# Decayed linear attention block followed by a routed top-4 expert layer

A Trainium2 kernel in raw Bass, and a series of changes to it. Each change is traced through the code, then its result is given.

The kernel first runs NB + 1 = 9 steps, one per batch row of 512 tokens and one to drain, which compute layer norms, the decayed linear attention and the router's top-4 picks. The Pool engine scatters each 128-row list, held in the ring of LISTS = 4 `list_row` buffers, into per-expert regions of `xlist`, with one indirect DMA per pick. A second loop then takes NT = 32 shared tiles and ROUTED routed tiles of 128 rows: PE fills `psG`, turns the activated halves into `psA` and fills `psY`, the Scalar engine evacuates `psA` into `aT` and `psY` into `y_sb`, and Vector splits values into fp16 pairs. The owner tables, computed once during the shared tiles, give the row offset and the expert of each routed tile, and Pool adds routed results into `acc` by accumulating DMAs. Each engine runs its own program, and only counted semaphores order one engine, or a DMA, against another.

## The inputs

The reference program's inputs, by name, type and shape:

~~~text
L0_attn_x: float32 [8, 512, 256]
L0_attn_w_qkv: float32 [256, 768]
L0_attn_w_out: float32 [256, 256]
L0_attn_decay_param: float32 [16]
L0_ffn_router_w: float32 [32, 256]
L0_ffn_router_b: float32 [32]
L0_ffn_gate_w: float32 [32, 192, 256]
L0_ffn_up_w: float32 [32, 192, 256]
L0_ffn_down_w: float32 [32, 256, 192]
L0_ffn_shared_gate_w: float32 [192, 256]
L0_ffn_shared_up_w: float32 [192, 256]
L0_ffn_shared_down_w: float32 [256, 192]
~~~

## The kernel

This version passes the check below. Parts that the changes do not touch are left out, as marked.

~~~python
import concourse.bass as bass
from concourse import mybir
from contextlib import ExitStack
def moe_block(nc, x, w_qkv, w_out, decay_param, router_w, router_b, gate_w, up_w, down_w,
              shared_gate_w, shared_up_w, shared_down_w, w_late, out):
    f32, f16, i32, u32 = mybir.dt.float32, mybir.dt.float16, mybir.dt.int32, mybir.dt.uint32
    ALU = mybir.AluOpType
    ACT = mybir.ActivationFunctionType
    AX = mybir.AxisListType
    P = 128
    NB, S, H = x.shape
    T = NB * S
    NT = T // P
    TS = S // P
    HC = H // P
    HEADS = decay_param.shape[0]
    D = H // HEADS
    E, I, _ = gate_w.shape
    K = 4
    LN_EPS = 1e-5
    DEN_EPS = 1e-6
    IC = I - P
    GU = 2 * I
    GUW = HC * 2 * GU
    DNW = 4 * H
    EW = GUW + DNW
    NE = E + 1
    PREP = 3
    EARLY = PREP * NB
    ROUTED = T * K // P + E - 1
    TILES = NT + ROUTED
    ROUND = 4
    DEEP = 16
    XG = 7
    BATCH = 8
    LISTED = (ROUTED + BATCH - 1) // BATCH * BATCH
    CAP = T + P
    ROW = 2 * H + 32
    ID_AT, SHARE_AT, EXP_AT = 2 * H, 2 * H + 8, 2 * H + 16
    SCALE = 1.8
    xv = x.rearrange("b (j p) h -> b p j h", p=P)
    ctx = ExitStack()
    with ctx:
        def sb(name, shape, dt):
            return ctx.enter_context(nc.sbuf_tensor(name, shape, dt))
        def ps(name, shape, dt=f32):
            return ctx.enter_context(nc.psum_tensor(name, shape, dt))
        def sem(name):
            return ctx.enter_context(nc.semaphore(name))
        ACCS = 3
        xrow = nc.dram_tensor("xrow_scratch", [T, ROW // 2], f32, kind="Internal").ap()
        xlist = nc.dram_tensor("xlist_scratch", [E * CAP, ROW // 2], f32, kind="Internal").ap()
        acc = [nc.dram_tensor(f"acc{n}_scratch", [T + P, H], f32, kind="Internal").ap() for n in range(ACCS)]
# ... lines 54 to 57 left out
        pad_block = nc.dram_tensor("pad_scratch", [P, ROW // 2], f32, kind="Internal").ap()
# ... lines 59 to 61 left out
        W = sb("W", [P, NE * EW], f16)
        LATE = (NE - EARLY) * EW // 2
        late = W[:, EARLY * EW:NE * EW].bitcast(f32)
        ARENA = 8448
        arena = sb("arena", [P, ARENA], f32)[:, :]
        def carver(region, size):
            at = [0]
            def carve(words):
                a = at[0]
                at[0] += words
                assert at[0] <= size, (at[0], size)
                return region[:, a:at[0]]
            return carve
# ... lines 75 to 103 left out
        STAGES = 2
        PART_AT = [0, GU, 2 * GU, 2 * GU + 2 * H]
        PARTS = len(PART_AT) - 1
# ... lines 107 to 115 left out
        STAGED = PREP * (3 * H + HC * (I + IC))
# ... lines 117 to 154 left out
        LISTS = 4
# ... lines 156 to 170 left out
        rb_row = x1_sb[0:1, 3, 0:E]
        psT = [ps(f"psT{n}", [P, 512]) for n in range(3)]
        psK = ps("psK", [P, S])
        psQ = ps("psQ", [P, S])
        psV = ps("psV", [P, S])
        psD = ps("psD", [P, 2, S])
        psX = [psT[0][:, 0:H].bitcast(f16), psT[1][:, 0:H].bitcast(f16)]
        psG = [psK, psQ]
        psN = [psK, psQ]
        psA = [bank[:, 0:3 * P // 2].bitcast(f16) for bank in (psV, psT[2])]
        psY = [psD[:, 0, 0:H], psD[:, 1, 0:H]]
        consts_loaded = sem("consts_loaded")
        wattn_loaded = sem("wattn_loaded")
        x_loaded = [sem(f"x_loaded{n}") for n in range(2)]
        residual_loaded = sem("residual_loaded")
        wstage_loaded = [sem(f"wstage_loaded{q}") for q in range(PREP)]
# ... lines 187 to 226 left out
        ids_made, route_made = sem("ids_made"), sem("route_made")
        share_shifted, share_exp, share_done = sem("share_shifted"), sem("share_exp"), sem("share_done")
        exps_done, picks_made, taken_done, seen_done = sem("exps_done"), sem("picks_made"), sem("taken_done"), sem("seen_done")
        rank_ready, picks_ranked, rank_done, dest_done = sem("rank_ready"), sem("picks_ranked"), sem("rank_done"), sem("dest_done")
        pay_stored = sem("pay_stored")
        list_loaded = [sem(f"list_loaded{n}") for n in range(LISTS)]
        rows_listed = [sem(f"rows_listed{n}") for n in range(LISTS)]
        dump_stored, zeros_made, zeros_stored = sem("dump_stored"), sem("zeros_made"), sem("zeros_stored")
        chain = sem("chain")
        counts_ready, counts_kept, pads_made, pad_stored, pads_listed = sem("counts_ready"), sem("counts_kept"), sem("pads_made"), sem("pad_stored"), sem("pads_listed")
        owner_done, owner_turned, tables_done = sem("owner_done"), sem("owner_turned"), sem("tables_done")
        late_loaded = [[sem(f"late_loaded{n}_{p}") for p in range(PARTS)] for n in range(STAGES)]
        late_hi, late_lo = sem("late_hi"), sem("late_lo")
# ... lines 240 to 250 left out
        def shared_tile(t):
            return 0 <= t < NT
        def routed_tile(t):
            return NT <= t < TILES
        def a_tile(t):
            return 0 <= t < TILES
        def listed(j):
            return rows_listed[j % LISTS], 16 * K * (j // LISTS + 1)
        LIST_FROM = [0, 0, 0] + [4 + 13 * n for n in range(NB - 2)] + [89]
        FETCHED = [(LIST_FROM[b] + 7) // K for b in range(NB + 2)]
        PADDED = [E * max(b - 1, 0) // (NB - 2) for b in range(NB + 1)]
        def y_sent(t):
            if shared_tile(t):
                return y_kept[t % ROUND], 16 * (t // ROUND + 1)
            return y_stored[t % ROUND], 16 * ((t - NT) // ROUND + 1)
        class Step:
            def __init__(self, b):
                self.b = b
                self.past, self.before, self.now, self.after = 2 <= b, 1 <= b <= NB, b < NB, b < NB - 1
        def steps(do):
            for b in range(NB + 1):
                do(Step(b))
        def wait_apart(eng, semaphore, value):
            eng.wait_ge(semaphore, value)
            nc.vector.memset(carrier[:, :], 0.0)
        BANK = {("prep", 0): 2, ("prep", 1): 0, ("prep", 2): 1, ("rank", 0): 2, ("prep", 3): 0, ("prep", 4): 1, ("prep", 5): 2,
                ("xn2", 0): 0, ("xn2", 1): 1, ("xn2", 2): 2, ("xn2", 3): 0, ("prep", 6): 2, ("prep", 7): 0, ("prep", 8): 1}
        ORDER = list(BANK)
        def bank_at(kind, n):
            return BANK[kind, n]
        def bank_of(kind, n):
            return psT[bank_at(kind, n)]
        def rank_bank(b):
            return psV if b < NB - 2 else bank_of("rank", 0)
        def evacuated(kind, n, b):
            if kind == "rank":
                return picks_ranked, b - 1
            if kind == "prep":
                return prep_lo, 9 * b + n + 1
            return xT2_ready, TS * (b - 1) + n + 1
        def there(kind, st):
            return {"rank": st.b >= NB, "prep": st.now, "xn2": st.before}[kind]
        def wait_bank(eng, kind, n, st):
            at = ORDER.index((kind, n))
            for b in range(st.b, -1, -1):
                for other in reversed(ORDER[:at] if b == st.b else ORDER):
                    if there(other[0], Step(b)) and bank_at(*other) == bank_at(kind, n):
                        eng.wait_ge(*evacuated(*other, b))
                        return
# ... lines 300 to 307 left out
        def staged(b):
            return 16 * 6 * (b + 1)
        LATE_N = NE - EARLY
        IN_LAST_PASS = STAGES * PARTS
        def late_part(t):
            k = t - 2 - (t - 2) // 4
            return divmod(IN_LAST_PASS + k, PARTS) if 2 <= t and t % 4 != 1 and IN_LAST_PASS + k < PARTS * LATE_N else None
        WS = 256.0
        @block.sync
        def _(sp):
            row_at = [[sp.alloc_register(f"row_at{half}_{n}") for n in range(BATCH)] for half in range(2)]
            row_of = [0] * TILES
            def rows_of(batch):
                sp.load(row_at[batch % 2], row_i[0:1, BATCH * batch:BATCH * (batch + 1)])
                for n, r in enumerate(row_at[batch % 2][0:ROUTED - BATCH * batch]):
                    row_of[NT + BATCH * batch + n] = sp.snap(r, min_val=0, max_val=E * CAP - P)
            def load_late(n, p):
                if n >= STAGES:
                    sp.wait_ge(late_lo, PARTS * (n - STAGES) + p + 1)
                sp.dma_start(stage[n % STAGES][p], w_late[n][:, PART_AT[p]:PART_AT[p + 1]]).then_inc(late_loaded[n % STAGES][p], 16)
            def load_tile(t):
                c = t % XG
                if t >= XG:
                    sp.wait_ge(x_turned, t - XG + 1)
                    if routed_tile(t - XG):
                        sp.wait_ge(share_picked, t - XG - NT + 1)
                if shared_tile(t):
                    sp.dma_start(xg_words[c][:, 0:H], xrow_tiles[t][:, 0:H]).then_inc(xg_loaded[c], 16)
                else:
                    if t == NT:
                        for j in range(NT - LISTS, NT):
                            sp.wait_ge(*listed(j))
                        sp.wait_ge(pads_listed, 16 * E)
                    if (t - NT) % BATCH == 0:
                        rows_of((t - NT) // BATCH)
                    sp.dma_start(xg_words[c], xlist[bass.ds(row_of[t], P)]).then_inc(xg_loaded[c], 16)
            sp.dma_start(x_sb[0], xv[0]).then_inc(x_loaded[0], 16)
            sp.dma_start(wqkv_sb, w_qkv.rearrange("(c p) n -> p c n", p=P)).then_inc(wattn_loaded, 16)
# ... lines 346 to 352 left out
            def store_payload(b):
                sp.wait_ge(ids_made, b + 1)
                sp.wait_ge(share_done, b + 1)
                sp.dma_start(xrow_v[b][:, :, H:ROW // 2], payload).then_inc(pay_stored, 16)
            FIRST = XG
            def load_list(j):
                if j >= LISTS:
                    sp.wait_ge(*listed(j - LISTS))
                if j == 0:
                    sp.wait_ge(pad_stored, 16)
                sp.wait_ge(xrow_stored, 16 * (j // TS + 1))
                sp.wait_ge(pay_stored, 16 * (j // TS + 1))
                sp.dma_start(list_row[j % LISTS][:, :], xrow_tiles[j]).then_inc(list_loaded[j % LISTS], 16)
            def step(st):
                b = st.b
# ... lines 368 to 413 left out
            AHEAD = XG - 1
            for t in range(TILES + ROUND):
# ... lines 416 to 424 left out
                if shared_tile(t - 3):
                    sp.wait_ge(y_done, t - 2)
                    sp.dma_start(acc1_tiles[t - 3], y_sb[(t - 3) % ROUND]).then_inc(y_kept[(t - 3) % ROUND], 16)
                if late_part(t - 2) and late_part(t - 2)[0] + STAGES < LATE_N:
                    n, p = late_part(t - 2)
                    load_late(n + STAGES, p)
            for c in range(ROUND):
                sp.wait_ge(*y_sent(TILES - ROUND + c))
            for b in range(NB):
                for n in range(ACCS):
# ... lines 435 to 439 left out
        def w_halves(e, part):
            off = 2 * part * GU if part < HC else GUW
            width = GU if part < HC else 2 * H
            return W[:, e * EW + off:e * EW + off + width], W[:, e * EW + off + width:e * EW + off + 2 * width], width
        @block.gpsimd
        def _(pool):
            nc.gpsimd.memset(ident32[:, :], 0.0).then_inc(setup_pool, 1)
            nc.gpsimd.memset(row_words, 0.0).then_inc(zeros_made, 1)
            nc.gpsimd.memset(headsel, 0.0).then_inc(setup_pool, 1)
            nc.gpsimd.memset(ones_row, 1.0).then_inc(consts_made, 1)
            nc.gpsimd.memset(mhalf[:, :], -0.5).then_inc(consts_made, 1)
            pool.wait_ge(setup_pool, 2)
            nc.gpsimd.affine_select(out=ident32[:, :], in_=ident32[:, :], compare_op=ALU.not_equal, fill=1.0,
                                    base=0, pattern=[[-1, P]], channel_multiplier=1).then_inc(consts_made, 1)
            hv = headsel.rearrange("p (h d) -> p h d", d=D)
            nc.gpsimd.affine_select(out=hv, in_=hv, compare_op=ALU.not_equal, fill=1.0,
                                    base=0, pattern=[[-1, HEADS], [0, D]], channel_multiplier=1).then_inc(consts_made, 1)
            pool.wait_ge(consts_made, 4)
            nc.gpsimd.tensor_copy(ident16[:, :], ident32[:, :]).then_inc(consts_made, 1)
            nc.gpsimd.iota(iota_i, [[1, E]], base=0, channel_multiplier=0).then_inc(setup_pool, 1)
            nc.gpsimd.iota(tiles_i[:, 0:2], [[P, 2]], base=0, channel_multiplier=1).then_inc(setup_pool, 1)
# ... lines 461 to 464 left out
            nc.gpsimd.memset(seen[0][:, :, :], 1 / TS).then_inc(route_made, 1)
            pool.wait_ge(setup_pool, 5)
            nc.gpsimd.tensor_copy(iota_e[:, :], iota_i).then_inc(route_made, 1)
            nc.gpsimd.tensor_copy(row[:, :], tiles_i[:, 0:2]).then_inc(route_made, 1)
            nc.gpsimd.affine_select(out=before[:, :], in_=before[:, :], compare_op=ALU.is_ge, fill=0.0,
                                    base=-1, pattern=[[1, P]], channel_multiplier=-1).then_inc(route_made, 1)
            nc.gpsimd.memset(pad_row, 0.0).then_inc(setup_pool, 1)
            pool.wait_ge(setup_pool, 6)
            nc.gpsimd.iota(pad_row[:, ID_AT // 2:ID_AT // 2 + 1].bitcast(i32), [[0, 1]], base=T, channel_multiplier=1).then_inc(pads_made, 1)
            def k_sum_product(b):
                pool.wait_ge(qphi_done, HC * b + 1)
                pool.wait_ge(ksum_done, HC * b + 1)
                nc.gpsimd.tensor_tensor(qks[0], qphi[0], ksum[0], ALU.mult).then_inc(qks_done, 1)
            def kv_sum_product(b, c):
                pool.wait_ge(kvsum_done, HC * b + c + 1)
                nc.gpsimd.tensor_tensor(kvsum[c], qphi[c], kvsum[c], ALU.mult).then_inc(qkv_done, 1)
            def root(n, b):
                pool.wait_ge(ln_vare[n], b + 1)
                if n == 0 and b >= 1:
                    pool.wait_ge(xn_ready, TS * b)
                nc.gpsimd.tensor_tensor(rstd[n][:, :], vare[n][:, :], mhalf[:, :], ALU.pow).then_inc(ln_rstd[n], 1)
                if n == 0:
                    pool.wait_ge(ln_less, b + 1)
                    pool.wait_ge(ln_rstd[0], b + 1)
                    nc.gpsimd.tensor_tensor(shift, less, rstd[0][:, :], ALU.mult).then_inc(ln_shift, 1)
            def list_rows(a, z):
                for n in range(a, z):
                    j = n // K
                    if n % K == 0:
                        pool.wait_ge(list_loaded[j % LISTS], 16 * (j // LISTS + 1))
                        pool.wait_ge(dest_done, j // TS + 1)
                    nc.gpsimd.indirect_dma_start(xlist[:, :], bass.IndirectOffsetOnAxis(ap=dest[:, n:n + 1], axis=0),
                                                 list_row[j % LISTS][:, :], None).then_inc(rows_listed[j % LISTS], 16)
            def number_rows(b):
                if b >= 1:
                    pool.wait_ge(pay_stored, 16 * b)
                nc.gpsimd.iota(ids, [[P, TS], [0, 1]], base=P * TS * b, channel_multiplier=1).then_inc(ids_made, 1)
            def step(st):
                b = st.b
                def list_some(a, z):
                    if b >= 2:
                        list_rows(min(LIST_FROM[b] + a, LIST_FROM[b + 1]), min(LIST_FROM[b] + z, LIST_FROM[b + 1]))
# ... lines 507 to 524 left out
                if st.now:
                    kv_sum_product(b, 1)
                list_some(12 if b >= 3 else 0, 20)
            root(0, 0)
            steps(step)
            number_rows(NB - 1)
            list_rows(LIST_FROM[NB + 1], K * NT)
            pool.wait_ge(x1_stored, 16 * NB)
            pool.wait_ge(dump_stored, 16 * 2)
            pool.wait_ge(zeros_stored, 16 * (NB + 1))
            for t in range(NT - ROUND, NT):
                pool.wait_ge(*y_sent(t))
            for t in range(NT, TILES):
                pool.wait_ge(token_copied, t - NT + 1)
                pool.wait_ge(y_done, t + 1)
                if t - ACCS >= NT:
                    pool.wait_ge(*y_sent(t - ACCS))
                nc.gpsimd.indirect_dma_start(acc[t % ACCS][:, :], bass.IndirectOffsetOnAxis(ap=token[:, (t - NT) % DEEP:(t - NT) % DEEP + 1], axis=0),
                                             y_sb[t % ROUND], None, compute_op=ALU.add).then_inc(y_stored[t % ROUND], 16)
        @block.scalar
        def _(act):
# ... lines 546 to 549 left out
            act.wait_ge(setup_mm, 1)
            nc.scalar.activation(decay[:, :], psT[0][:, 0:HC], ACT.Exp, scale=-1.0).then_inc(setup_act, 1)
            nc.scalar.activation(head_sums, psT[1][:, 0:P].rearrange("p (h d) -> p h d", d=D)[:, :, 0], ACT.Copy).then_inc(setup_act, 1)
            nc.scalar.activation(rb[:, :], psV[:, 0:E], ACT.Copy).then_inc(setup_act, 1)
            nc.scalar.activation(rwT[:, :, 0, :], psD[:, 0, 0:HC * E].rearrange("p (c e) -> p c e", c=HC), ACT.Copy).then_inc(setup_act, 1)
            nc.scalar.activation(minus16, ident32[:, :], ACT.Copy, scale=-1 / WS).then_inc(minus_made, 1)
            def act_tile(t):
                if t == 0:
# ... lines 558 to 570 left out
                if a_tile(t - 2):
# ... lines 572 to 576 left out
                    if routed_tile(t - 2):
                        act.wait_ge(share_picked, t - 2 - NT + 1)
                        nc.scalar.activation(y_sb[(t - 2) % ROUND], psY[t % 2], ACT.Copy, scale=share[:, (t - 2 - NT) % DEEP:(t - 2 - NT) % DEEP + 1]).then_inc(y_done, 1)
                    else:
                        nc.scalar.activation(y_sb[(t - 2) % ROUND], psY[t % 2], ACT.Copy, scale=1 / WS).then_inc(y_done, 1)
                if late_part(t):
                    if t == 2:
# ... lines 584 to 586 left out
            def late_high(n, p):
                act.wait_ge(late_loaded[n % STAGES][p], 16 * (n // STAGES + 1))
                hi, _, _ = w_halves(EARLY + n, p)
                nc.scalar.activation(hi, stage[n % STAGES][p], ACT.Copy, scale=WS).then_inc(late_hi, 1)
            def share_out(b):
                act.wait_ge(share_shifted, b + 1)
                nc.scalar.activation(shares, shares, ACT.Exp).then_inc(share_exp, 1)
            def norm_in(b):
                act.wait_ge(ln_shift, b + 1)
                if b >= 1:
                    act.wait_ge(xn_transposed, HC * b)
                for j in range(TS):
                    nc.scalar.activation(xn[:, j], x_sb[b % 2][:, j], ACT.Identity, bias=shift[:, j:j + 1], scale=rstd[0][:, j:j + 1]).then_inc(xn_ready, 1)
            def xn_out(b):
                for c in range(HC):
                    act.wait_ge(xn_transposed, HC * b + c + 1)
                    nc.scalar.activation(xnT[:, c, :], psN[c][:, :], ACT.Copy).then_inc(xnT_ready, 1)
            def rows_hi(b, h):
                act.wait_ge(xn2_ready, TS * b + 2 * h + 2)
                nc.scalar.activation(rows[:, 2 * h:2 * h + 2, 0:H], xn2[:, 2 * h:2 * h + 2], ACT.Copy).then_inc(hi_done, 1)
            def prep_high(b, n):
                act.wait_ge(prep_transposed, 9 * b + n + 1)
                dst, _, width = w_halves(PREP * b + n // 3, n % 3)
                nc.scalar.activation(dst, bank_of("prep", n)[:, 0:width], ACT.Copy, scale=WS).then_inc(prep_hi, 1)
            def prep_low(b, n):
                act.wait_ge(prep_less, 9 * b + n + 1)
                _, dst, width = w_halves(PREP * b + n // 3, n % 3)
                nc.scalar.activation(dst, bank_of("prep", n)[:, 0:width], ACT.Copy, scale=WS).then_inc(prep_lo, 1)
            def k_parts(b, c):
                act.wait_ge(k_ready, HC * b + c + 1)
                if b >= 1:
                    act.wait_ge(kvsum_done, HC * (b - 1) + c + 1)
                nc.scalar.activation(kv[c], psK[:, :], ACT.Exp)
                nc.scalar.activation(kphi[c], psK[:, :], ACT.Relu).then_inc(k_acted, 1)
            def q_parts(b, c):
                act.wait_ge(q_ready, HC * b + c + 1)
                if b >= 1:
                    act.wait_ge(qkv_done, HC * (b - 1) + c + 1)
                nc.scalar.activation(qks[c], psQ[:, :], ACT.Exp)
                nc.scalar.activation(qphi[c], psQ[:, :], ACT.Relu).then_inc(q_acted, 1)
            def step(st):
# ... lines 628 to 633 left out
                if st.before:
                    act.wait_ge(den_inverted, b)
                    nc.scalar.activation(attn_words.rearrange("p (n d) -> p n d", d=D), rden[:, :].unsqueeze(2).to_broadcast([P, TS * HEADS, D]), ACT.Copy).then_inc(rden_spread, 1)
                if st.now:
                    q_parts(b, 0)
# ... lines 639 to 684 left out
        def _(dve):
            def norm_stats(n, src, b):
# ... lines 687 to 693 left out
                wait_apart(dve, ln_aggr[n], TS * b + TS)
                nc.vector.tensor_scalar(vare[n][:, :], mv[n][:, :, 1], LN_EPS, None, ALU.add).then_inc(ln_vare[n], 1)
                if n == 0:
                    nc.vector.tensor_scalar(less, mv[0][:, :, 0], -1.0, None, ALU.mult).then_inc(ln_less, 1)
            dve.wait_ge(x_loaded[0], 16)
            norm_stats(0, x_sb[0], 0)
            dve.wait_ge(setup_act, 4)
            nc.vector.tensor_scalar(decay[:, :], decay[:, :], 1.0, None, ALU.add).then_inc(setup_dve, 1)
            nc.vector.tensor_tensor(rwT[:, :, 1, :], psD[:, 0, 0:HC * E].rearrange("p (c e) -> p c e", c=HC),
                                    rwT[:, :, 0, :], ALU.subtract).then_inc(setup_dve, 1)
# ... lines 704 to 706 left out
            dve.wait_ge(setup_dve, 3)
            def norm(n, dst, src, b, done):
                dve.wait_ge(ln_rstd[n], b + 1)
                for j in range(TS):
                    nc.vector.tensor_scalar(dst[:, j], src[:, j], mv[n][:, j, 0:1], rstd[n][:, j:j + 1],
                                            ALU.subtract, ALU.mult).then_inc(done, 1)
            def add_logits(b):
                dve.wait_ge(logits_ready, TS * b)
                nc.vector.tensor_tensor(logits[:, :, :], psD[:, 0, 0:TS * E].rearrange("p (j e) -> p j e", e=E),
                                        rb[:, :].unsqueeze(1).to_broadcast([P, TS, E]), ALU.add).then_inc(logits_done, 1)
            def invert(b):
                dve.wait_ge(den_ready, b)
                nc.vector.tensor_scalar(rden[:, :], psD[:, 0, 0:TS * HEADS], DEN_EPS, None, ALU.max).then_inc(den_clipped, 1)
                dve.wait_ge(den_clipped, b)
                nc.vector.reciprocal(rden[:, :], rden[:, :]).then_inc(den_inverted, 1)
            def split_rows(b):
                for h in range(2):
                    part = slice(2 * h, 2 * h + 2)
                    dve.wait_ge(hi_done, 2 * b + h + 1)
                    dve.wait_ge(xn2_ready, TS * b + 2 * h + 2)
                    nc.vector.tensor_tensor(rows[:, part, H:2 * H], xn2[:, part], rows[:, part, 0:H], ALU.subtract).then_inc(split_done, 1)
            def phi(b, c):
                n = HC * b + c
                dve.wait_ge(k_acted, n + 1)
                nc.vector.scalar_tensor_tensor(kphi[c], kv[c], 1.0, kphi[c], ALU.min, ALU.add).then_inc(kphi_done, 1)
                dve.wait_ge(q_acted, n + 1)
                nc.vector.scalar_tensor_tensor(qphi[c], qks[c], 1.0, qphi[c], ALU.min, ALU.add).then_inc(qphi_done, 1)
            def k_sum(b, c):
                n = HC * b + c
                dve.wait_ge(kphi_done, n + 1)
                nc.vector.tensor_tensor_scan(ksum[c], decay[:, c:c + 1].to_broadcast([P, S]), kphi[c], 0.0, ALU.mult, ALU.add).then_inc(ksum_done, 1)
            def k_times_v(b, c):
                dve.wait_ge(v_ready, HC * b + c + 1)
                if not (isinstance(b, int) and b == 0):
                    dve.wait_ge(attn_done, HC * b)
                nc.vector.tensor_tensor(kv[c], psV[:, :], kphi[c], ALU.mult).then_inc(kv_done, 1)
            def kv_sum(b, c):
                dve.wait_ge(kv_done, HC * b + c + 1)
                nc.vector.tensor_tensor_scan(kvsum[c], decay[:, c:c + 1].to_broadcast([P, S]), kv[c], 0.0, ALU.mult, ALU.add).then_inc(kvsum_done, 1)
            def step(st):
                b = st.b
# ... lines 748 to 752 left out
                if st.before:
                    for c in range(HC):
                        if c == 0:
                            dve.wait_ge(rden_turned, b)
                            dve.wait_ge(qkv_done, HC * b)
                        nc.vector.tensor_tensor(attnT[:, c, :], kvsum[c], psD[:, c, :], ALU.mult).then_inc(attn_done, 1)
                if st.past:
                    count_rows(b - 2)
# ... lines 761 to 783 left out
                    split_rows(b - 1)
                if st.now:
                    phi(b, 1)
                    k_sum(b, 1)
                    dve.wait_ge(ksum_done, HC * b + HC)
                    nc.vector.tensor_tensor(qks[1], qphi[1], ksum[1], ALU.mult).then_inc(qks_made, 1)
                    if st.before:
                        add_logits(b)
                    kv_sum(b, 0)
                    k_times_v(b, 1)
                    kv_sum(b, 1)
                    invert(b + 1)
                if b == NB:
                    for m in range(2, STAGES * PARTS):
                        late_low(*divmod(m, PARTS))
# ... lines 799 to 807 left out
            links = [0]
            def link(instruction):
                links[0] += 1
                instruction.then_inc(chain, 1)
                dve.wait_ge(chain, links[0])
            def choose(b):
                v = nc.vector
                if b >= 1:
                    dve.wait_ge(pay_stored, 16 * b)
                v.tensor_tensor(shares, top8[:, :, 0:K], top8[:, :, 0:1].to_broadcast([P, TS, K]), ALU.subtract).then_inc(share_shifted, 1)
                dve.wait_ge(topi_done, TS * (b + 1))
                v.tensor_copy(row_experts, idx8[:, :, 0:K]).then_inc(exps_done, 1)
            def count_rows(b):
                v = nc.vector
                dve.wait_ge(exps_done, b + 1)
                v.tensor_tensor(picks_v, iota_e[:, :].unsqueeze(1).unsqueeze(1).to_broadcast([P, TS, K, E]),
                                row_experts.unsqueeze(3).to_broadcast([P, TS, K, E]), ALU.is_equal).then_inc(picks_made, 1)
                dve.wait_ge(picks_made, b + 1)
                link(v.tensor_tensor(paired, picks_v[:, :, 0:2], picks_v[:, :, 2:K], ALU.add))
                v.tensor_tensor(taken[:, :, :], paired[:, :, 0], paired[:, :, 1], ALU.add).then_inc(taken_done, 1)
                dve.wait_ge(taken_done, b + 1)
                v.tensor_tensor(seen[(b + 1) % 2][:, :, :], seen[b % 2][:, :, :], taken[:, :, :], ALU.add).then_inc(seen_done, 1)
# ... lines 830 to 832 left out
            def rank_picks(b):
                v = nc.vector
                dve.wait_ge(rank_ready, b + 1)
                v.tensor_tensor(ranked_v, picks_v, rank_bank(b)[:, 0:TS * E].rearrange("p (j e) -> p j e", j=TS).unsqueeze(2).to_broadcast([P, TS, K, E]),
                                ALU.mult).then_inc(picks_ranked, 1)
                dve.wait_ge(picks_ranked, b + 1)
                v.tensor_reduce(rank[:, :], ranked.rearrange("p (n e) -> p n e", e=E), AX.X, ALU.add).then_inc(rank_done, 1)
# ... lines 840 to 849 left out
            def count_tiles():
                v = nc.vector
                dve.wait_ge(counts_ready, 1)
                v.tensor_copy(counts[:, :], psD[:, 0, 0:E]).then_inc(counts_kept, 1)
                dve.wait_ge(counts_kept, 1)
                link(v.tensor_scalar(tiles_i[:, :], counts[:, :], -1.0, None, ALU.add))
                link(v.tensor_scalar(tiles_i[:, :], tiles_i[:, :], P.bit_length() - 1, None, ALU.arith_shift_right))
            def end_tiles():
                v = nc.vector
                v.scalar_tensor_tensor(at_end[:, :], iota_e[:, :], float(CAP), counts[:, :], ALU.mult, ALU.add)
                link(v.tensor_copy(tiles[:, :], tiles_i[:, :]))
                link(v.tensor_tensor_scan(tile_end[:, :], one[:, :].to_broadcast([P, E]), tiles[:, :], 0.0, ALU.mult, ALU.add))
                link(v.scalar_tensor_tensor(at_end[:, :], tile_end[:, :], -float(P), at_end[:, :], ALU.mult, ALU.add))
                link(v.tensor_tensor(step_up[:, 0:E - 1], at_end[:, 1:E], at_end[:, 0:E - 1], ALU.subtract))
            def own_tiles(n):
                v = nc.vector
                link(v.tensor_scalar(ended[n][:, :], tile_end[:, :], row[:, n:n + 1], None, ALU.is_le, ALU.add, accum_out=owner[:, n:n + 1]))
                link(v.tensor_tensor(ended[n][:, 0:E - 1], ended[n][:, 0:E - 1], step_up[:, 0:E - 1], ALU.mult))
                link(v.tensor_reduce(first[:, n:n + 1], ended[n][:, 0:E - 1], AX.X, ALU.add))
            def place_tiles():
                v = nc.vector
                link(v.scalar_tensor_tensor(first[:, :], row[:, :], float(P), first[:, :], ALU.mult, ALU.add))
                link(v.tensor_scalar(first[:, :], first[:, :], at_end[:, 0:1], None, ALU.add))
                v.scalar_tensor_tensor(first_row[:, :], owner[:, :], float(E), first[:, :], ALU.is_lt, ALU.mult).then_inc(owner_done, 1)
            def tables_out():
                v = nc.vector
                dve.wait_ge(owner_turned, 1)
                link(v.tensor_copy(owner_all[:, :], psD[:, 0, 0:LISTED]))
                v.tensor_scalar(owner_i[:, :], owner_all[0:1, :], float(E - 1), float(EW), ALU.min, ALU.mult).then_inc(tables_done, 1)
                v.tensor_copy(row_i[:, :], psD[0:1, 0, LISTED:2 * LISTED]).then_inc(tables_done, 1)
            def turn_out(t):
                dve.wait_ge(x_turned, t + 1)
                nc.vector.tensor_copy(xT[t % 2].rearrange("p s c t -> p (s c t)"), psX[t % 2]).then_inc(xT_done, 1)
            def share_pick(t):
                if routed_tile(t):
                    if t - NT >= DEEP:
                        dve.wait_ge(y_done, t - DEEP + 1)
                        dve.wait_ge(*y_sent(t - DEEP))
                    n = (t - NT) % DEEP
                    came = xg[t % XG]
                    nc.vector.tensor_copy(token[:, n:n + 1], came[:, ID_AT:ID_AT + 2].bitcast(i32)).then_inc(token_copied, 1)
                    nc.vector.scalar_tensor_tensor(matched[:, n * K:(n + 1) * K], came[:, EXP_AT:EXP_AT + 2 * K].bitcast(f32), owner_all[:, t - NT:t - NT + 1],
                                                   came[:, SHARE_AT:SHARE_AT + 2 * K].bitcast(f32), ALU.is_equal, ALU.mult,
                                                   accum_out=share[:, n:n + 1]).then_inc(share_picked, 1)
            def dve_tile(t):
                if t == 0:
                    choose(NB - 1)
                    turn_out(0)
                    count_rows(NB - 1)
                if t == 8:
                    tables_out()
                if a_tile(t + 1):
                    turn_out(t + 1)
                if a_tile(t):
                    dve.wait_ge(silu_done, t + 1)
                    nc.vector.scalar_tensor_tensor(act32[t % 2], psG[t % 2][:, I:GU], 1 / WS, gate, ALU.mult, ALU.mult).then_inc(a_done, 1)
                if a_tile(t + 1):
# ... lines 907 to 919 left out
                    late_low(*late_part(t - 1))
                if a_tile(t):
                    dve.wait_ge(a_hi_done, t + 1)
                    both = halves[t % 2]
                    nc.vector.tensor_tensor(both[:, I:2 * P], act32[t % 2][:, P:I], both[:, P:I], ALU.subtract).then_inc(a_split, 1)
                    nc.vector.tensor_tensor(both[:, 2 * P:3 * P], act32[t % 2][:, 0:P], both[:, 0:P], ALU.subtract).then_inc(a_split, 1)
            def late_low(n, p):
                dve.wait_ge(late_hi, PARTS * n + p + 1)
                hi, lo, _ = w_halves(EARLY + n, p)
                nc.vector.scalar_tensor_tensor(lo, stage[n % STAGES][p], WS, hi, ALU.mult, ALU.subtract).then_inc(late_lo, 1)
            dve.wait_ge(route_made, 7)
            steps(step)
            for t in range(TILES + 1):
                dve_tile(t)
            for b in range(NB):
# ... lines 935 to 939 left out
        def _(pe):
# ... lines 941 to 949 left out
            def xn_in(b):
                pe.wait_ge(xn_ready, TS * b + TS)
                for c in range(HC):
                    if b >= 1:
                        pe.wait_ge((k_acted, q_acted)[c], HC * b)
                    for j in range(TS):
                        last = nc.tensor.transpose(psN[c][:, j * P:(j + 1) * P], xn[:, j, c * P:(c + 1) * P], ident32[:, :])
                    last.then_inc(xn_transposed, 1)
# ... lines 958 to 974 left out
            def prep_minus_high(b, n):
                pe.wait_ge(prep_hi, 9 * b + n + 1)
                hi, _, width = w_halves(PREP * b + n // 3, n % 3)
                nc.tensor.matmul(bank_of("prep", n)[:, 0:width], minus16, hi, start=False, stop=True, skip_group_check=True).then_inc(prep_less, 1)
            def rank_rows(b):
                pe.wait_ge(taken_done, b + 1)
# ... lines 981 to 995 left out
            def count():
                pe.wait_ge(seen_done, NB)
                pe.wait_ge(logits_done, NB + 1)
                for j in range(TS):
                    last = nc.tensor.matmul(psD[:, 0, 0:E], ones16, seen[NB % 2][:, j, :], start=(j == 0), stop=(j == TS - 1))
                last.then_inc(counts_ready, 1)
            def turn_owners():
                pe.wait_ge(owner_done, 1)
                for n in range(2):
                    width = min(P, LISTED - n * P)
                    nc.tensor.matmul(psD[:, 0, n * P:n * P + width], owner[:, n:n + 1].to_broadcast([P, P]), ident32[:, 0:width], start=True, stop=True)
                    last = nc.tensor.transpose(psD[0:1, 0, LISTED + n * P:LISTED + (n + 1) * P], first_row[:, n:n + 1], ident32[:, :])
                last.then_inc(owner_turned, 1)
            def turn_in(t):
                pe.wait_ge(xg_loaded[t % XG], 16 * (t // XG + 1))
                for n in range(2 * HC):
                    last = nc.tensor.transpose(psX[t % 2][:, n * P:(n + 1) * P], xg[t % XG][:, n * P:(n + 1) * P], ident16[:, :])
                last.then_inc(x_turned, 1)
            expert_at = [[pe.alloc_register(f"expert_at{half}_{n}") for n in range(BATCH)] for half in range(2)]
            at_of = [0] * TILES
            def experts_of(batch):
                pe.load(expert_at[batch % 2], owner_i[0:1, BATCH * batch:BATCH * (batch + 1)])
                for n, r in enumerate(expert_at[batch % 2][0:ROUTED - BATCH * batch]):
                    at_of[NT + BATCH * batch + n] = pe.snap(r, min_val=0, max_val=(E - 1) * EW)
            def weights(t, off, width, height=P):
                if shared_tile(t):
                    return W[0:height, off:off + width]
                return W[0:height, bass.ds(at_of[t] + (EW + off), width)]
            def pe_tile(t):
                if t == 0:
# ... lines 1026 to 1029 left out
                if a_tile(t):
                    pe.wait_ge(xT_done, t + 1)
                    n = 0
                    for sx, sw in ((0, 0), (0, 1), (1, 0)):
                        for h in range(HC):
                            last = nc.tensor.matmul(psG[t % 2][:, 0:GU], xT[t % 2][:, sx, h], weights(t, (2 * h + sw) * GU, GU),
                                                    start=(n == 0), stop=(n == 3 * HC - 1))
                            n += 1
                    last.then_inc(gu_ready, 1)
                if t + 4 >= NT and (t + 4 - NT) % BATCH == 0 and t + 4 < TILES:
                    experts_of((t + 4 - NT) // BATCH)
                if routed_tile(t):
                    for q in range(4):
                        pe.lower_ap(weights(t, GUW + q * H, H))
                if a_tile(t + 1):
                    turn_in(t + 1)
                if t == 0:
                    rank_rows(NB - 1)
                    count()
                if t == 2:
                    pe.wait_ge(picks_ranked, NB)
                if a_tile(t - 1):
                    u = (t - 1) % 2
                    pe.wait_ge(a_split, 2 * t)
                    for n in range(3):
                        last = nc.tensor.transpose(psA[u][:, n * P:(n + 1) * P], halves[u][:, n * P:(n + 1) * P], ident16[:, :])
                    last.then_inc(a_turned, 1)
                if t == 2:
                    pe.wait_ge(counts_kept, 1)
                if t == 8:
                    pe.wait_ge(y_done, 5)
                    turn_owners()
                    pe.wait_ge(tables_done, 2)
                if a_tile(t - 2):
                    u = t % 2
                    pe.wait_ge(aT_done, t - 1)
                    parts = ((0, 0, P), (1, 1, P), (2, 0, P), (0, 2, P), (1, 3, P))
                    for n, (part, q, height) in enumerate(parts):
                        last = nc.tensor.matmul(psY[u], aT[u][0:height, part], weights(t - 2, GUW + q * H, H, height), start=(n == 0), stop=(n == len(parts) - 1))
                    last.then_inc(y_ready, 1)
                if routed_tile(t + 1):
                    for part in range(2 * HC):
                        pe.lower_ap(weights(t + 1, part * GU, GU))
            def hold_clock(n, bank=psV[:, :]):
                for _ in range(n):
                    nc.tensor.matmul(bank, ident16[:, :], W[:, 0:S], start=True, stop=True)
            def project(dst, st, c, which, acted, ready):
                n = HC * st.b + c
# ... lines 1078 to 1145 left out
                def next_keys():
                    if st.after:
                        pe.wait_ge(xnT_ready, HC * (b + 1) + HC)
                        project(psK, Step(b + 1), 0, 1, k_acted, k_ready)
# ... lines 1150 to 1198 left out
_INS = ['L0_attn_x', 'L0_attn_w_qkv', 'L0_attn_w_out', 'L0_attn_decay_param', 'L0_ffn_router_w', 'L0_ffn_router_b',
        'L0_ffn_gate_w', 'L0_ffn_up_w', 'L0_ffn_down_w', 'L0_ffn_shared_gate_w', 'L0_ffn_shared_up_w', 'L0_ffn_shared_down_w']
_OUTS = [((8, 512, 256), 'float32')]
def laid_out(gate, up, down):
    import numpy as _np
    n, i, h = gate.shape
    gu = _np.concatenate([gate, up], axis=1).reshape(n, 2 * i, h // 128, 128).transpose(0, 3, 2, 1).reshape(n, 128, -1)
    turned = down.transpose(0, 2, 1)
    return _np.concatenate([gu, turned[:, :128], _np.concatenate([turned[:, 128:], turned[:, 128:]], axis=1)], axis=2)
def kernel(**inputs):
# ... lines 1209 to 1216 left out
    for name in _INS + ['w_late']:
        a = _np.ascontiguousarray(given[name])
        arrays[f"in_{name}_dram"] = a
        args.append(nc.dram_tensor(f"in_{name}_dram", a.shape, _mybir.dt.from_np(a.dtype), kind="ExternalInput").ap())
    for i, (shape, dtype) in enumerate(_OUTS):
        dt = _mybir.dt.from_np(_np.dtype(dtype))
        args.append(nc.dram_tensor(f"out_{i}_dram", shape, dt, kind="ExternalOutput").ap())
# ... lines 1224 to 1228 left out
~~~

## The check

Each version is built for the chip and then run in the instruction-level simulator with its race detector on. The run must end, and the outputs must be finite and agree with the reference within bounds. A version can fail by a data race (a PSUM bank conflict among them), a semaphore race, a deadlock, NaN or inf, wrong values, a read of memory that it has not written, or a refusal by the build. The simulator fills memory that was never written with NaN and refuses most reads of bytes that still belong to an earlier tile.

## Change 1, to the kernel above

~~~diff
--- before.py
+++ after.py
@@ -230,7 +230,7 @@
         rank_ready, picks_ranked, rank_done, dest_done = sem("rank_ready"), sem("picks_ranked"), sem("rank_done"), sem("dest_done")
         pay_stored = sem("pay_stored")
         list_loaded = [sem(f"list_loaded{n}") for n in range(LISTS)]
-        rows_listed = [sem(f"rows_listed{n}") for n in range(LISTS)]
+        rows_listed = [sem(f"rows_listed{n}") for n in range(K)]
         dump_stored, zeros_made, zeros_stored = sem("dump_stored"), sem("zeros_made"), sem("zeros_stored")
         chain = sem("chain")
         counts_ready, counts_kept, pads_made, pad_stored, pads_listed = sem("counts_ready"), sem("counts_kept"), sem("pads_made"), sem("pad_stored"), sem("pads_listed")
@@ -255,7 +255,7 @@
         def a_tile(t):
             return 0 <= t < TILES
         def listed(j):
-            return rows_listed[j % LISTS], 16 * K * (j // LISTS + 1)
+            return [(rows_listed[k], 16 * (j + 1)) for k in range(K)]
         LIST_FROM = [0, 0, 0] + [4 + 13 * n for n in range(NB - 2)] + [89]
         FETCHED = [(LIST_FROM[b] + 7) // K for b in range(NB + 2)]
         PADDED = [E * max(b - 1, 0) // (NB - 2) for b in range(NB + 1)]
@@ -335,8 +335,8 @@
                     sp.dma_start(xg_words[c][:, 0:H], xrow_tiles[t][:, 0:H]).then_inc(xg_loaded[c], 16)
                 else:
                     if t == NT:
-                        for j in range(NT - LISTS, NT):
-                            sp.wait_ge(*listed(j))
+                        for done in listed(NT - 1):
+                            sp.wait_ge(*done)
                         sp.wait_ge(pads_listed, 16 * E)
                     if (t - NT) % BATCH == 0:
                         rows_of((t - NT) // BATCH)
@@ -357,7 +357,8 @@
             FIRST = XG
             def load_list(j):
                 if j >= LISTS:
-                    sp.wait_ge(*listed(j - LISTS))
+                    for done in listed(j - LISTS):
+                        sp.wait_ge(*done)
                 if j == 0:
                     sp.wait_ge(pad_stored, 16)
                 sp.wait_ge(xrow_stored, 16 * (j // TS + 1))
@@ -493,8 +494,10 @@
                     if n % K == 0:
                         pool.wait_ge(list_loaded[j % LISTS], 16 * (j // LISTS + 1))
                         pool.wait_ge(dest_done, j // TS + 1)
+                    if n >= 2:
+                        pool.wait_ge(rows_listed[(n - 2) % K], 16 * ((n - 2) // K + 1))
                     nc.gpsimd.indirect_dma_start(xlist[:, :], bass.IndirectOffsetOnAxis(ap=dest[:, n:n + 1], axis=0),
-                                                 list_row[j % LISTS][:, :], None).then_inc(rows_listed[j % LISTS], 16)
+                                                 list_row[j % LISTS][:, :], None).then_inc(rows_listed[n % K], 16)
             def number_rows(b):
                 if b >= 1:
                     pool.wait_ge(pay_stored, 16 * b)
~~~

The change keeps rows_listed per pick instead of per list slot, makes listed return K waits, and holds each scatter for the one two before it. Two things are to be checked: whether at most one scatter is in flight on each rows_listed semaphore, and whether the waits from listed in load_list and load_tile cover every scatter of the lists concerned.

Scatter n raises `rows_listed[n % K]` by 16, so with K = 4 scatters n and n + 4 are neighbours on one semaphore. For scatter n + 2 the line `pool.wait_ge(rows_listed[(n - 2) % K], 16 * ((n - 2) // K + 1))` names scatter n: semaphore n % 4, value 16 * (n // 4 + 1). By then exactly n // 4 + 1 scatters have been issued on that semaphore, so the value is the sum of all its increments and needs all 16 of scatter n. Scatter n + 4 follows n + 2 in the Pool program and is issued after scatter n has landed. Scatters 0 and 1 go unheld, each the first on its own semaphore.

List j owns scatters 4j to 4j + 3, the (j + 1)-th on each semaphore. `listed(j)` returns four waits for 16 * (j + 1), which together mean that all four have landed. load_list thus refills `list_row[j % LISTS]` only after the four scatters of list j - 4 have read it. At `t == NT` the four waits ask for 16 * 32 = 512 each, which is all 128 scatters.

Verdict: it passes the check.

Result: the version passed the check.

## Change 2, to the kernel above

~~~diff
--- before.py
+++ after.py
@@ -33,6 +33,7 @@
     DEEP = 16
     XG = 7
     BATCH = 8
+    FEW = 4
     LISTED = (ROUTED + BATCH - 1) // BATCH * BATCH
     CAP = T + P
     ROW = 2 * H + 32
@@ -177,6 +178,7 @@
         psX = [psT[0][:, 0:H].bitcast(f16), psT[1][:, 0:H].bitcast(f16)]
         psG = [psK, psQ]
         psN = [psK, psQ]
+        psO = psT[2][:, 3 * P // 2:]
         psA = [bank[:, 0:3 * P // 2].bitcast(f16) for bank in (psV, psT[2])]
         psY = [psD[:, 0, 0:H], psD[:, 1, 0:H]]
         consts_loaded = sem("consts_loaded")
@@ -256,7 +258,7 @@
             return 0 <= t < TILES
         def listed(j):
             return rows_listed[j % LISTS], 16 * K * (j // LISTS + 1)
-        LIST_FROM = [0, 0, 0] + [4 + 13 * n for n in range(NB - 2)] + [89]
+        LIST_FROM = [0, 0, 0] + [4 + 13 * n for n in range(NB - 2)] + [79]
         FETCHED = [(LIST_FROM[b] + 7) // K for b in range(NB + 2)]
         PADDED = [E * max(b - 1, 0) // (NB - 2) for b in range(NB + 1)]
         def y_sent(t):
@@ -487,9 +489,11 @@
                     pool.wait_ge(ln_less, b + 1)
                     pool.wait_ge(ln_rstd[0], b + 1)
                     nc.gpsimd.tensor_tensor(shift, less, rstd[0][:, :], ALU.mult).then_inc(ln_shift, 1)
-            def list_rows(a, z):
+            def list_rows(a, z, paced=False):
                 for n in range(a, z):
                     j = n // K
+                    if paced:
+                        pool.wait_ge(x_turned, (n - a) // 2 + 2)
                     if n % K == 0:
                         pool.wait_ge(list_loaded[j % LISTS], 16 * (j // LISTS + 1))
                         pool.wait_ge(dest_done, j // TS + 1)
@@ -528,7 +532,7 @@
             root(0, 0)
             steps(step)
             number_rows(NB - 1)
-            list_rows(LIST_FROM[NB + 1], K * NT)
+            list_rows(LIST_FROM[NB + 1], K * NT, paced=True)
             pool.wait_ge(x1_stored, 16 * NB)
             pool.wait_ge(dump_stored, 16 * 2)
             pool.wait_ge(zeros_stored, 16 * (NB + 1))
@@ -874,9 +878,9 @@
             def tables_out():
                 v = nc.vector
                 dve.wait_ge(owner_turned, 1)
-                link(v.tensor_copy(owner_all[:, :], psD[:, 0, 0:LISTED]))
+                link(v.tensor_copy(owner_all[:, :], psO[:, 0:LISTED]))
                 v.tensor_scalar(owner_i[:, :], owner_all[0:1, :], float(E - 1), float(EW), ALU.min, ALU.mult).then_inc(tables_done, 1)
-                v.tensor_copy(row_i[:, :], psD[0:1, 0, LISTED:2 * LISTED]).then_inc(tables_done, 1)
+                v.tensor_copy(row_i[:, :], psO[0:1, LISTED:2 * LISTED]).then_inc(tables_done, 1)
             def turn_out(t):
                 dve.wait_ge(x_turned, t + 1)
                 nc.vector.tensor_copy(xT[t % 2].rearrange("p s c t -> p (s c t)"), psX[t % 2]).then_inc(xT_done, 1)
@@ -896,8 +900,6 @@
                     choose(NB - 1)
                     turn_out(0)
                     count_rows(NB - 1)
-                if t == 8:
-                    tables_out()
                 if a_tile(t + 1):
                     turn_out(t + 1)
                 if a_tile(t):
@@ -923,6 +925,8 @@
                     both = halves[t % 2]
                     nc.vector.tensor_tensor(both[:, I:2 * P], act32[t % 2][:, P:I], both[:, P:I], ALU.subtract).then_inc(a_split, 1)
                     nc.vector.tensor_tensor(both[:, 2 * P:3 * P], act32[t % 2][:, 0:P], both[:, 0:P], ALU.subtract).then_inc(a_split, 1)
+                if t == 7:
+                    tables_out()
             def late_low(n, p):
                 dve.wait_ge(late_hi, PARTS * n + p + 1)
                 hi, lo, _ = w_halves(EARLY + n, p)
@@ -1003,20 +1007,20 @@
                 pe.wait_ge(owner_done, 1)
                 for n in range(2):
                     width = min(P, LISTED - n * P)
-                    nc.tensor.matmul(psD[:, 0, n * P:n * P + width], owner[:, n:n + 1].to_broadcast([P, P]), ident32[:, 0:width], start=True, stop=True)
-                    last = nc.tensor.transpose(psD[0:1, 0, LISTED + n * P:LISTED + (n + 1) * P], first_row[:, n:n + 1], ident32[:, :])
+                    nc.tensor.matmul(psO[:, n * P:n * P + width], owner[:, n:n + 1].to_broadcast([P, P]), ident32[:, 0:width], start=True, stop=True)
+                    last = nc.tensor.transpose(psO[0:1, LISTED + n * P:LISTED + n * P + width], first_row[0:width, n:n + 1] if width < P else first_row[:, n:n + 1], ident32[0:width, 0:width])
                 last.then_inc(owner_turned, 1)
             def turn_in(t):
                 pe.wait_ge(xg_loaded[t % XG], 16 * (t // XG + 1))
                 for n in range(2 * HC):
                     last = nc.tensor.transpose(psX[t % 2][:, n * P:(n + 1) * P], xg[t % XG][:, n * P:(n + 1) * P], ident16[:, :])
                 last.then_inc(x_turned, 1)
-            expert_at = [[pe.alloc_register(f"expert_at{half}_{n}") for n in range(BATCH)] for half in range(2)]
+            expert_at = [[pe.alloc_register(f"expert_at{half}_{n}") for n in range(FEW)] for half in range(2)]
             at_of = [0] * TILES
             def experts_of(batch):
-                pe.load(expert_at[batch % 2], owner_i[0:1, BATCH * batch:BATCH * (batch + 1)])
-                for n, r in enumerate(expert_at[batch % 2][0:ROUTED - BATCH * batch]):
-                    at_of[NT + BATCH * batch + n] = pe.snap(r, min_val=0, max_val=(E - 1) * EW)
+                pe.load(expert_at[batch % 2], owner_i[0:1, FEW * batch:FEW * (batch + 1)])
+                for n, r in enumerate(expert_at[batch % 2][0:ROUTED - FEW * batch]):
+                    at_of[NT + FEW * batch + n] = pe.snap(r, min_val=0, max_val=(E - 1) * EW)
             def weights(t, off, width, height=P):
                 if shared_tile(t):
                     return W[0:height, off:off + width]
@@ -1036,8 +1040,8 @@
                                                     start=(n == 0), stop=(n == 3 * HC - 1))
                             n += 1
                     last.then_inc(gu_ready, 1)
-                if t + 4 >= NT and (t + 4 - NT) % BATCH == 0 and t + 4 < TILES:
-                    experts_of((t + 4 - NT) // BATCH)
+                if t + 4 >= NT and (t + 4 - NT) % FEW == 0 and t + 4 < TILES:
+                    experts_of((t + 4 - NT) // FEW)
                 if routed_tile(t):
                     for q in range(4):
                         pe.lower_ap(weights(t, GUW + q * H, H))
@@ -1051,6 +1055,8 @@
                 if a_tile(t - 1):
                     u = (t - 1) % 2
                     pe.wait_ge(a_split, 2 * t)
+                    if t == 8:
+                        pe.wait_ge(tables_done, 2)
                     for n in range(3):
                         last = nc.tensor.transpose(psA[u][:, n * P:(n + 1) * P], halves[u][:, n * P:(n + 1) * P], ident16[:, :])
                     last.then_inc(a_turned, 1)
~~~

The change moves the owner tables from psD to psO, shifts tables_out, adds a wait on tables_done, loads expert_at by FEW, and paces the last list_rows by x_turned. Two things are to be checked: whether turn_owners is issued ahead of the first wait on tables_done in pe_tile, and whether every weights address is lowered before experts_of reloads its register.

In step 8 of pe_tile the new `pe.wait_ge(tables_done, 2)` follows `pe.wait_ge(a_split, 2 * t)` in the `a_tile(t - 1)` block. `turn_owners()` is called further down, after `pe.wait_ge(y_done, 5)`. The two increments of tables_done come from tables_out, which Vector enters at the end of step 7 through `dve.wait_ge(owner_turned, 1)`. owner_turned is raised by the last transpose of turn_owners. PE thus holds at tables_done 0 of 2, Vector holds at owner_turned 0 of 1, and the increment Vector needs stands behind the PE wait. The circle is closed.

experts_of(batch) runs in step NT - 4 + 4 * batch and reloads the half that served four tiles, the last of them the tile of the step before. Tile m lowers its gate addresses at the end of step m - 1 and its down addresses in step m, both before that reload. The second place holds.

A second fault lies behind the circle: turn_owners would write psO just after a_turned releases psA[1], in the same bank. PE stops before reaching it.

Verdict: it deadlocks.

Result: the version deadlocked.

~~~text
DeadlockException: Deadlock detected!
simulate(): machine quiescent with 25 timeline(s) still parked — deadlock:
  core 0 I-11237: parked on DeviceAcquire { device: Engine { engine: PE, component: WAIT_STAGE }, role: OTHER, parts: DeviceParts { mask: 65535, mode: 0 } }
  core 0 I-11237: parked on SemWait { wait: SyncWait { sync_type: semaphore, id: 196, ant_name: Some("tables_done"), wait_mode: sem_ge_imm, wait_value: Some(2), wait_reg: None }, receive_overhead_ns: 29 }
  core 0 I-11238: parked on DeviceAcquire { device: Engine { engine: PE, component: WAIT_STAGE }, role: OTHER, parts: DeviceParts { mask: 65535, mode: 0 } }
  core 0 I-11239: parked on DeviceAcquire { device: Engine { engine: PE, component: WAIT_STAGE }, role: OTHER, parts: DeviceParts { mask: 65535, mode: 0 } }
[cut]
~~~

## Change 3, to the kernel above

~~~diff
--- before.py
+++ after.py
@@ -177,6 +177,7 @@
         psX = [psT[0][:, 0:H].bitcast(f16), psT[1][:, 0:H].bitcast(f16)]
         psG = [psK, psQ]
         psN = [psK, psQ]
+        psO = psT[2][:, 3 * P // 2:]
         psA = [bank[:, 0:3 * P // 2].bitcast(f16) for bank in (psV, psT[2])]
         psY = [psD[:, 0, 0:H], psD[:, 1, 0:H]]
         consts_loaded = sem("consts_loaded")
@@ -256,7 +257,7 @@
             return 0 <= t < TILES
         def listed(j):
             return rows_listed[j % LISTS], 16 * K * (j // LISTS + 1)
-        LIST_FROM = [0, 0, 0] + [4 + 13 * n for n in range(NB - 2)] + [89]
+        LIST_FROM = [0, 0, 0] + [13 * n for n in range(NB - 2)] + [79]
         FETCHED = [(LIST_FROM[b] + 7) // K for b in range(NB + 2)]
         PADDED = [E * max(b - 1, 0) // (NB - 2) for b in range(NB + 1)]
         def y_sent(t):
@@ -487,9 +488,11 @@
                     pool.wait_ge(ln_less, b + 1)
                     pool.wait_ge(ln_rstd[0], b + 1)
                     nc.gpsimd.tensor_tensor(shift, less, rstd[0][:, :], ALU.mult).then_inc(ln_shift, 1)
-            def list_rows(a, z):
+            def list_rows(a, z, paced=False):
                 for n in range(a, z):
                     j = n // K
+                    if paced:
+                        pool.wait_ge(x_turned, (n - a) // 2 + 2)
                     if n % K == 0:
                         pool.wait_ge(list_loaded[j % LISTS], 16 * (j // LISTS + 1))
                         pool.wait_ge(dest_done, j // TS + 1)
@@ -528,7 +531,7 @@
             root(0, 0)
             steps(step)
             number_rows(NB - 1)
-            list_rows(LIST_FROM[NB + 1], K * NT)
+            list_rows(LIST_FROM[NB + 1], K * NT, paced=True)
             pool.wait_ge(x1_stored, 16 * NB)
             pool.wait_ge(dump_stored, 16 * 2)
             pool.wait_ge(zeros_stored, 16 * (NB + 1))
@@ -787,9 +790,9 @@
                     k_sum(b, 1)
                     dve.wait_ge(ksum_done, HC * b + HC)
                     nc.vector.tensor_tensor(qks[1], qphi[1], ksum[1], ALU.mult).then_inc(qks_made, 1)
+                    kv_sum(b, 0)
                     if st.before:
                         add_logits(b)
-                    kv_sum(b, 0)
                     k_times_v(b, 1)
                     kv_sum(b, 1)
                     invert(b + 1)
@@ -874,9 +877,9 @@
             def tables_out():
                 v = nc.vector
                 dve.wait_ge(owner_turned, 1)
-                link(v.tensor_copy(owner_all[:, :], psD[:, 0, 0:LISTED]))
+                link(v.tensor_copy(owner_all[:, :], psO[:, 0:LISTED]))
                 v.tensor_scalar(owner_i[:, :], owner_all[0:1, :], float(E - 1), float(EW), ALU.min, ALU.mult).then_inc(tables_done, 1)
-                v.tensor_copy(row_i[:, :], psD[0:1, 0, LISTED:2 * LISTED]).then_inc(tables_done, 1)
+                v.tensor_copy(row_i[:, :], psO[0:1, LISTED:2 * LISTED]).then_inc(tables_done, 1)
             def turn_out(t):
                 dve.wait_ge(x_turned, t + 1)
                 nc.vector.tensor_copy(xT[t % 2].rearrange("p s c t -> p (s c t)"), psX[t % 2]).then_inc(xT_done, 1)
@@ -896,8 +899,6 @@
                     choose(NB - 1)
                     turn_out(0)
                     count_rows(NB - 1)
-                if t == 8:
-                    tables_out()
                 if a_tile(t + 1):
                     turn_out(t + 1)
                 if a_tile(t):
@@ -923,6 +924,8 @@
                     both = halves[t % 2]
                     nc.vector.tensor_tensor(both[:, I:2 * P], act32[t % 2][:, P:I], both[:, P:I], ALU.subtract).then_inc(a_split, 1)
                     nc.vector.tensor_tensor(both[:, 2 * P:3 * P], act32[t % 2][:, 0:P], both[:, 0:P], ALU.subtract).then_inc(a_split, 1)
+                if t == 7:
+                    tables_out()
             def late_low(n, p):
                 dve.wait_ge(late_hi, PARTS * n + p + 1)
                 hi, lo, _ = w_halves(EARLY + n, p)
@@ -1003,8 +1006,8 @@
                 pe.wait_ge(owner_done, 1)
                 for n in range(2):
                     width = min(P, LISTED - n * P)
-                    nc.tensor.matmul(psD[:, 0, n * P:n * P + width], owner[:, n:n + 1].to_broadcast([P, P]), ident32[:, 0:width], start=True, stop=True)
-                    last = nc.tensor.transpose(psD[0:1, 0, LISTED + n * P:LISTED + (n + 1) * P], first_row[:, n:n + 1], ident32[:, :])
+                    nc.tensor.matmul(psO[:, n * P:n * P + width], owner[:, n:n + 1].to_broadcast([P, P]), ident32[:, 0:width], start=True, stop=True)
+                    last = nc.tensor.transpose(psO[0:1, LISTED + n * P:LISTED + n * P + width], first_row[0:width, n:n + 1] if width < P else first_row[:, n:n + 1], ident32[0:width, 0:width])
                 last.then_inc(owner_turned, 1)
             def turn_in(t):
                 pe.wait_ge(xg_loaded[t % XG], 16 * (t // XG + 1))
~~~

The change moves the owner tables from psD to psO, runs tables_out at the end of step 7, swaps kv_sum with add_logits, and paces the last list_rows by x_turned. Two things are to be checked: whether no engine evacuates psA[1] while turn_owners and tables_out use psO in psT[2], and whether turn_owners needs nothing that dve_tile issues after tables_out.

psA[1] takes columns 0 to 191 of psT[2] and psO the columns from 192 on; psT[2] is [128, 512] fp32, one 2 KiB bank on every partition. In step 8 of pe_tile u is 1: three transposes write psA[1] and raise a_turned to 8, which releases the Scalar engine's copy into aT[1]. PE asks for that copy only in step 9, where `pe.wait_ge(aT_done, t - 1)` needs 8. turn_owners follows the transposes within step 8, behind `pe.wait_ge(y_done, 5)`, which counts the output copy of tile 4, and `pe.wait_ge(owner_done, 1)`. Neither covers the copy out of psA[1], so PE can write psO while Scalar reads the same bank and partitions. The Trainium skill's page "PSUM — Partial Sum Buffer" makes that a collision with wrong data, disjoint columns included.

The end of dve_tile(7) and the old place at the top of dve_tile(8) are adjacent in Vector's program. The increments that step 8 needs first, a_split 16 and xT_done 9, are issued earlier in dve_tile(7). The second place holds, and the bank is raced on.

Verdict: it fails with a data race.

Result: the version failed with a data race.

~~~text
PsumBankConflict: PSUM bank conflict (core 0): Activation READ(psT2) and the earlier PE WRITE(psT2) both use PSUM bank 2, partitions 0-31, and nothing orders them: the earlier instruction is PE instruction #1276 and engine Activation is only synchronized with PE instructions through #1273. Two engines may not access one 2048-byte PSUM bank within the same 32-partition quadrant at the same time, reads included and whether or not their bytes overlap (here partitions 0-127 on PE and 0-127 on Activation): the bank is one single-ported RAM per partition and the hardware does not arbitrate. On trn2 the NEFF runs to completion and NRT reports TRAINIUM_NC_ERROR_TYPE_PSUM_COLLISION (NRT_EXEC_COMPLETED_WITH_ERR, code 1004), a colliding read can return corrupted data and a colliding Activation or DVE write is mostly dropped; measured for every pairing of a PE write, an Activation read or write and a DVE read or write in one block, clean across quadrants and across banks. Order the two with a semaphore wait, or put them on different banks. (neuron-cc's scheduler fences such pairs, in a pass concourse does not run; Tile serializes the accesses to each PSUM bank.)
[cut]
~~~
